# A change to a kernel

A Trainium2 kernel in raw Bass. Each change is traced through the code before it is run; then its result is given, and at the end why.

## The inputs

The reference program's inputs, by name, type and shape:

~~~text
L0_attn_x: float32 [1, 2048, 128]
L0_attn_Wq: float32 [128, 128]
L0_attn_Wk: float32 [128, 128]
L0_attn_Wv: float32 [128, 128]
L0_attn_Wo: float32 [128, 128]
L0_attn_gamma: float32 [128]
L0_attn_beta: float32 [128]
L0_ffn_ln1_w: float32 [128]
L0_ffn_ln2_w: float32 [128]
L0_ffn_Wq: float32 [128, 128]
L0_ffn_bq: float32 [128]
L0_ffn_Wk: float32 [128, 32]
L0_ffn_bk: float32 [32]
L0_ffn_Wv: float32 [128, 32]
L0_ffn_bv: float32 [32]
L0_ffn_qn_w: float32 [8]
L0_ffn_kn_w: float32 [8]
L0_ffn_Wg: float32 [8, 8]
L0_ffn_bg: float32 [8]
L0_ffn_Wo: float32 [128, 128]
L0_ffn_bo: float32 [128]
L0_ffn_Wr: float32 [128, 8]
L0_ffn_br: float32 [8]
L0_ffn_W1: float32 [8, 128, 512]
L0_ffn_b1: float32 [8, 512]
L0_ffn_W2: float32 [8, 256, 128]
L0_ffn_b2: float32 [8, 128]
~~~

## The kernel

This version passes the check below. Parts that the changes do not touch are left out, as marked.

~~~python
import numpy as np
from contextlib import ExitStack
import concourse.bass as bass
from concourse import mybir
F32 = mybir.dt.float32
BF16 = mybir.dt.bfloat16
I32 = mybir.dt.int32
U32 = mybir.dt.uint32
ALU = mybir.AluOpType
ACT = mybir.ActivationFunctionType
AX = mybir.AxisListType.X
P = 128
S = 2048
T = S // P
NH, HD = 16, 8
NKV = 4
HG = 4
NA = NH // HG
NG = 2 * NA
CH = 512
NC = S // CH
BPC = CH // P
NE, HID = 8, 256
# ... lines 24 to 32 left out
NT = S // P + NE - 1
ROW = P + 1
YRING = 4
LAG = 2
RING = 8
NBUF = 3
STAGED = 4
SLOT_GROUP = [0, 1, 4, 2, 5, 3, 6, 7]
SLOT_OF = [SLOT_GROUP.index(NA + a) for a in range(NA)]
# ... lines 42 to 45 left out
STEPS = [s for c in range(NC) for s in chunk_steps(c)]
NS = len(STEPS)
N = NS * NG
FIRST = [min(s for s in range(NS) if STEPS[s][0] == c) for c in range(NC)]
LAST = [max(s for s in range(NS) if STEPS[s][0] == c) for c in range(NC)]
DIAGONAL = [s for s in range(NS) if STEPS[s][1][0][0] >= BPC * STEPS[s][0]]
SEQ = [(slot, s) for c in range(NC) for slot in range(2) for s in range(FIRST[c], LAST[c] + 1)]
SEQ += [(slot, s) for slot in range(2, NG) for s in range(NS)]
INDEX = {step: n for n, step in enumerate(SEQ)}
CHUNKS = [(slot, STEPS[s][0]) for slot, s in SEQ if s in LAST]
CHUNK_NO = {chunk: k for k, chunk in enumerate(CHUNKS)}
def at(slot, s):
    return INDEX[slot, s]
def width(s):
    return sum(CH - q0 for kb, q0, col in STEPS[s][1])
def masked(n):
    return 2 * sum(len(STEPS[s][1]) for slot, s in SEQ[:n + 1] if s in DIAGONAL)
def ended(n):
# ... lines 64 to 69 stand in the diff
def item_width(i):
    qb, kc = ITEMS[i]
    return (qb % BPC + 1) * P if kc == qb // BPC else CH
def spread_maxima():
    out = [[] for _ in range(N)]
    for a, (first, end) in enumerate(MAX_SPAN):
        total = sum(width(SEQ[n][1]) + 400 for n in range(first, end))
        work = HG * sum(item_width(i) + 64 for i in range(len(ITEMS)))
# ... lines 78 to 83 stand in the diff
                u += 1
    return out
MAXIMA = spread_maxima()
def unit_number(unit):
    a, item, hh = unit
    return UNITS * a + HG * item + hh
def maxima_at(n):
    u = MAXIMA[n] if n < N else []
# ... lines 92 to 94 left out
def maxima_end(a, c):
    return max(n for n in range(N) for u in MAXIMA[n] if u[0] == a and ITEMS[u[1]][0] // BPC == c)
# ... lines 97 to 101 left out
    FRONT_AT[18 + 4 * c] = [("AV", c)]
PROLOGUE = [("X", 0), ("P", 0), ("P", 1), ("Q", 0), ("K", 0), ("X", 1), ("P", 2), ("P", 3), ("X", 2)]
VALUES_AT = {max(at(slot - 2, NS - 1), at(slot - 1, 0)) + 4: slot for slot in range(2, NG)}
SHIFT_AT = {}
# ... lines 106 to 125 stand in the diff
for j in range(NT + 2):
# ... lines 127 to 134 stand in the diff
    out = []
    ring = [4, 5, 7, 0, 1, 2, 3, 6]
    for i, w in enumerate(PROLOGUE):
        out.append((w, ring[i % 8], "A" if w[0] == "X" else "D"))
    free = 0
    for n in range(END):
        if n == 0:
            for bank in (0, 1, 2, 3):
                out.append((("scores", bank), bank, None))
        if n == LAG:
            out.append((("values", 0), 6, None))
        parts = maxima_at(n)
        for u in (*parts[0], *parts[1]):
            out.append((("unit", unit_number(u)), 4 + unit_number(u) % 2, "M"))
        if ended(n - LAG - 1) is not None:
            out.append((("turn", ended(n - LAG - 1)), 7, "D"))
        for u in parts[2]:
            out.append((("unit", unit_number(u)), 4 + unit_number(u) % 2, "M"))
        for name, k in works(n):
            if name == "M":
                if k < NT:
                    out.append((("up", k), 4, "D"))
                if 1 <= k <= NT:
                    out.append((("ut", k - 1), 5, "A"))
                if k >= 2:
                    out.append((("y", k - 2), 7, "D"))
            elif (name, k) in [w for ws in FRONT_AT.values() for w in ws]:
                out.append(((name, k), (4, 5, 7)[free % 3], "A" if name in ("X", "AV") else "D"))
                free += 1
            else:
                out.append(((name, k), 7, "A" if name in ("O", "G", "H", "E", "L") else "D"))
# ... lines 166 to 170 left out
READ = {r: {key: i for i, key in enumerate([k for k, b, x in USES if x == r])} for r in ("A", "D")}
def before_use():
    out, last = {}, {}
    for key, bank, reader in USES:
        out[key] = last.get(bank)
        last[bank] = key
# ... lines 177 to 181 left out
L_WA, L_WO, L_WG, L_BO, L_WR, L_BR = 0, 512, 640, 768, 896, 904
# ... lines 183 to 185 left out
def build(nc, x, front, late, const, W1, W2, b1, b2, out):
    with ExitStack() as ctx:
        def sb(name, shape, dt=F32):
            return ctx.enter_context(nc.sbuf_tensor(name, shape, dt))
        def sem(name):
            return ctx.enter_context(nc.semaphore(name))
        XN = sb("XN", [P, T, P])
        QA = sb("QA", [P, NBUF, NC, HG, CH], BF16)
        KA = sb("KA", [P, NBUF, NC, HG, CH], BF16)
        PR = sb("PR", [P, RING, 2, CH])
# ... lines 196 to 198 left out
        AOF = sb("AOF", [P, T, ROW])
# ... lines 200 to 203 left out
        LAT = sb("LAT", [P, NL])
# ... lines 205 to 217 left out
        HS = sb("HS", [P, 3, BPC * 20])
# ... lines 219 to 226 left out
        CNT = sb("CNT", [P, 4, NE])
        POSF = sb("POSF", [P, T])
        POS = sb("POS", [P, T], U32)
        EIDF = sb("EIDF", [P, NT])
        EID = sb("EID", [P, NT], I32)
        YIF = sb("YIF", [P, NT])
# ... lines 233 to 239 left out
        SPARE = CON[:, K_SPARE:K_SPARE + NT]
        TILE = CON[:, K_TILE:K_TILE + NT]
# ... lines 242 to 244 left out
        WA = LAT[:, L_WA:L_WA + 4 * P].rearrange("p (a n) -> p a n", a=4)
# ... lines 246 to 248 left out
        def flat(stack, b, dt=F32):
            f = stack[:, b, :, :, :].rearrange("p c h s -> p (c h s)")
            return f.bitcast(F32) if dt is F32 else f
        q2, k2 = flat(QA, 2), flat(KA, 2)
        RT = q2[:, 0:640].rearrange("p (t h d) -> p t h d", t=BPC, h=NH + NKV)
        HSQ = q2[:, 640:1280].rearrange("p (t h d) -> p t h d", t=BPC, h=NH + NKV)
        TMP = q2[:, 1280:1920].rearrange("p (a t h d) -> p a t h d", a=2, t=BPC, h=NH + NKV)
# ... lines 256 to 259 left out
        SP3 = [flat(s, 2, BF16)[:, half + i * PARTS * CH:half + (i + 1) * PARTS * CH]
               .rearrange("p (i n) -> p i n", i=PARTS) for s in (QA, KA) for i in range(2)]
        KS3 = flat(QA, 2, BF16)[:, half + 2 * PARTS * CH:half + 2 * PARTS * CH + 2 * PARTS * P]\
# ... lines 263 to 269 left out
        H2T = AOF
# ... lines 271 to 273 left out
        EQ = vf[:, P:P + NT * NE].rearrange("p (j e) -> p j e", j=NT)
        LG = vx[:, 0:4 * T * NE].rearrange("p (a t e) -> p a t e", a=4, t=T)
        TE = vx[0:PARTS * NE, 4 * T * NE:4 * T * NE + NT * P // 2].bitcast(BF16).rearrange("p (j n) -> p j n", j=NT)
        W1S = flat(QA, 2).rearrange("p (e n) -> p e n", e=NE)
        W2S = flat(KA, 2)[:, 0:2048].rearrange("p (e m n) -> p e m n", e=NE, m=2)
        XG = flat(KA, 2)[:, 2048:2048 + 3 * CH].rearrange("p (a n) -> p a n", a=3)
        XS = flat(QA, 0)[:, 0:NT * ROW].rearrange("p (t n) -> p t n", t=NT)
        k0 = flat(KA, 0)
        LNO = k0[:, 0:2 * CH].rearrange("p (a t n) -> p a t n", a=2, t=BPC)
        LNT = k0[:, 1024:1024 + S]
        SG = FC[:, 0, :].rearrange("p (a n) -> p a n", a=2)
        UA = FC[:, 1, :].rearrange("p (a n) -> p a n", a=2)
# ... lines 286 to 296 stand in the diff
        KPF = [nc.dram_tensor(f"k_shared_{c}", [PARTS, NKV, HD, CH], BF16, kind="Internal").ap() for c in range(NC)]
        XGD = nc.dram_tensor("expert_tokens", [NT * P, ROW], F32, kind="Internal").ap()
        YD = nc.dram_tensor("expert_outputs", [S + NT * P, P], F32, kind="Internal").ap()
        s_x = [sem(f"x_loaded_{c}") for c in range(NC)]
# ... lines 301 to 303 left out
        s_v = sem("vector_chain")
# ... lines 305 to 335 left out
        s_ex = sem("probabilities_ready")
# ... lines 337 to 339 left out
        s_pv = sem("value_products_done")
# ... lines 341 to 351 left out
        s_zd = sem("expert_tokens_zeroed")
# ... lines 353 to 357 left out
        s_h2 = sem("ffn_tile_normed")
        s_oh = sem("onehot_ready")
        s_cb = sem("tile_counts_ready")
        s_pos = sem("places_ready")
        s_eid = sem("tile_experts_ready")
        s_mv = sem("tokens_moved")
        s_xs = sem("expert_tokens_loaded")
# ... lines 365 to 367 left out
        s_y = [sem(f"expert_output_stored_{a}") for a in range(YRING)]
        s_yl = [sem(f"expert_outputs_loaded_{c}") for c in range(NC)]
        s_xr = sem("x_reloaded")
        s_v4 = sem("first_variances_ready")
        s_d4 = sem("first_deviations_inverted")
        s_ln = sem("ln_operand_ready")
        s_lt = sem("layernorm_turned")
# ... lines 375 to 380 stand in the diff
            engine.wait_ge(s_fl, FILL[key] + 1)
        def read(engine, key):
            sems = {"A": s_ra, "D": s_rd}
            engine.wait_ge(sems[READER[key]], READ[READER[key]][key] + 1)
# ... lines 385 to 392 left out
        def _(sp):
            xv = x[0].rearrange("(t p) n -> p t n", p=P)
            sp.dma_start(XN[:, 0:4, :], xv[:, 0:4, :]).then_inc(s_x[0], 16)
            sp.dma_start(CON[:, :], const).then_inc(s_kc, 16)
            for c in range(1, NC):
                sp.dma_start(XN[:, 4 * c:4 * c + 4, :], xv[:, 4 * c:4 * c + 4, :]).then_inc(s_x[c], 16)
# ... lines 399 to 402 left out
            def constant_shift(b):
                for i in range(2):
                    sp.dma_start(QA[STACK + i:STACK + i + 1, b, :, :, :].rearrange("p c h (t s) -> p (c h t) s", s=P),
# ... lines 406 to 413 left out
            def load(slot, c):
                b, g = slot % NBUF, SLOT_GROUP[slot]
                for j in range(PARTS):
                    sp.dma_start(QA[r * j:r * (j + 1), b, c, :, :].rearrange("p h s -> p (h s)"),
                                 QP[c][j, g].rearrange("d h s -> d (h s)").unsqueeze(1)
                                 .broadcast_to([HD, PARTS, HG * CH])).then_inc(s_st[b][c], 16)
                for j in range(PARTS):
                    if g < NKV:
# ... lines 422 to 434 left out
            def store_first(c, isk):
                m = NC + 2 * c + isk
                sp.wait_ge(s_lo, 2 * NC + 2 * c + isk + 1)
                dst = KPA[c][:, 0:NA] if isk else QP[c][:, NA:NG]
# ... lines 439 to 459 left out
            def shift(k):
                a, c = k // NC, k % NC
                b, n = SLOT_OF[a] % NBUF, HG * BPC
                read(sp, ("T", k))
                for i in range(2):
                    sp.dma_start(QA[STACK + i:STACK + i + 1, b, c, :, :].rearrange("p h (t s) -> p (h t) s", s=P),
                                 MROW[i * n:(i + 1) * n, k % 2, :]).then_inc(s_sh[b][c], 16)
            def event(name, k):
                if name == "load":
                    sp.wait_ge(s_sc, 2 * (at(k - NBUF, NS - 1) + 1))
                    for c in range(NC):
                        load(k, c)
                    if k == FFN_SLOT:
# ... lines 473 to 475 left out
                if name == "biases":
# ... lines 477 to 480 left out
                    sp.dma_start(XGD.rearrange("(j p) n -> p j n", p=P),
                                 ZERO[:, :].unsqueeze(1).broadcast_to([P, NT, ROW])).then_inc(s_zd, 16)
                if name == "experts":
                    sp.wait_ge(s_sc, 2 * at(FFN_SLOT + 1, 0))
                    sp.dma_start(W1S, W1).then_inc(s_moe, 16)
                    sp.dma_start(W2S, W2).then_inc(s_moe, 16)
                if name == "tokens":
# ... lines 488 to 508 stand in the diff
                sp.dma_start(ov[:, 4 * c:4 * c + 4, :], RS[:, 4 * c:4 * c + 4, :]).then_inc(s_out, 16)
            sp.wait_ge(s_out, 16 * NC)
        @block.gpsimd
        def _(gp):
            n_links = [0]
            def link(ins):
                n_links[0] += 1
                ins.then_inc(s_g, 1)
                gp.wait_ge(s_g, n_links[0])
            gp.memset(MHALF[:, :], -0.5).then_inc(s_half, 1)
            gp.memset(ONEB[:, :], 1.0).then_inc(s_1b, 1)
            for b in range(2):
                link(gp.memset(VA[:, b, :, :, :].rearrange("p t h n -> p (t h) n"), 0.0))
                gp.memset(VA[:, b, :, :, HD:HD + 1].rearrange("p t h n -> p (t h) n"), 1.0).then_inc(s_vz, 1)
            gp.wait_ge(s_half, 1)
            gp.wait_ge(s_vz, 2)
            def power(out_, in_, n, ready, number, done):
                gp.wait_ge(ready, number)
                gp.tensor_tensor(out_, in_, MHALF[:, 0:n], ALU.pow).then_inc(done, 1)
            def tiles(c):
                return slice(BPC * c, BPC * (c + 1))
            def rstd(c):
                power(ST[:, 1, tiles(c)], ST[:, 0, tiles(c)], BPC, s_var, c + 1, s_rstd)
            def rms(c):
                power(ST[:, 3, tiles(c)], ST[:, 2, tiles(c)], BPC, s_ms, c + 1, s_rms)
            def rope_second(c):
                qk = QKV[:, c % 2, :, 0:160].rearrange("p t (h d) -> p t h d", d=HD)
                r2, tmp = RT[:, :, :, H2:HD], TMP[:, 1, :, :, :]
                cos = FRC[:, F_COS:F_COS + T * H2].rearrange("p (t n) -> p t n", t=T)[:, tiles(c), :]
                sin = FRC[:, F_SIN:F_SIN + T * H2].rearrange("p (t n) -> p t n", t=T)[:, tiles(c), :]
                shape = [P, BPC, NH + NKV, H2]
                read(gp, ("P", 2 * c + 1))
                if c >= 1:
                    gp.wait_ge(s_qk, c)
                link(gp.tensor_tensor(r2, qk[:, :, :, 0:H2], sin.unsqueeze(2).broadcast_to(shape), ALU.mult))
                link(gp.tensor_tensor(tmp, qk[:, :, :, H2:HD], cos.unsqueeze(2).broadcast_to(shape), ALU.mult))
                gp.tensor_tensor(r2, r2, tmp, ALU.add).then_inc(s_r2, 1)
            def keep_values(c):
                v = QKV[:, c % 2, :, 160:192]
                for b in range(2):
                    gp.tensor_copy(VA[:, b, tiles(c), :, 0:HD],
                                   v[:, :, b * HD:(b + 1) * HD].unsqueeze(2).broadcast_to([P, BPC, HG, HD]))\
                      .then_inc(s_va, 1)
                gp.tensor_copy(VF[:, tiles(c), :], v).then_inc(s_vf, 1)
            def build_values(slot):
                g = SLOT_GROUP[slot]
                gp.wait_ge(s_pv, at(slot - 2, NS - 1) + 1)
                dst = VA[:, slot % 2, :, :, 0:HD]
                if g < NKV:
                    gp.wait_ge(s_vf, NC)
                    src = VF[:, :, g * HD:(g + 1) * HD].unsqueeze(2).broadcast_to([P, T, HG, HD])
                else:
                    read(gp, ("AV", NC - 1))
                    src = VXA[:, :, (g - NA) * 32:(g - NA + 1) * 32].rearrange("p t (h d) -> p t h d", h=HG)
                gp.tensor_copy(dst, src).then_inc(s_va, 1)
            def masks(n):
                s = SEQ[n][1]
                for p in range(2):
                    gp.wait_ge(s_ex, 2 * n + p + 1)
                    for kb, q0, col0 in STEPS[s][1]:
                        v = PR[:, (2 * n + p) % RING, :, col0:col0 + P]
                        gp.affine_select(out=v, in_=v, compare_op=ALU.is_ge, fill=0.0, base=0,
# ... lines 571 to 581 left out
            keep_values(1)
            def biased(c):
                filled(gp, ("X", NC - 1))
                gp.wait_ge(s_lc, 16)
# ... lines 586 to 592 stand in the diff
                if n == 1:
                    rope_second(2)
                    rms(3)
                    keep_values(2)
# ... lines 597 to 599 left out
                if n == 20:
                    link(gp.memset(ZERO[:, :], 0.0))
                    gp.sem_inc(s_zz, 1)
                if n in VALUES_AT:
                    build_values(VALUES_AT[n])
                if n in (30, 32, 34, 36):
                    biased((30, 32, 34, 36).index(n))
                for o, ws in FFN_AT.items():
# ... lines 608 to 621 stand in the diff
                for w, j in MOE_AT.get(n, ()):
                    if w == "M" and j >= 2:
                        i = j - 2
                        if i == 0:
                            gp.wait_ge(s_yi, 1)
                        read(gp, ("y", i))
                        gp.indirect_dma_start(YD, bass.IndirectOffsetOnAxis(YI[:, i:i + 1], 0), YS[:, i % YRING, :], None)\
                          .then_inc(s_y[i % YRING], 16)
        @block.scalar
        def _(act):
            act.dma_start(FRC[:, :], front).then_inc(s_fc, 16)
            def turned(c):
                filled(act, ("X", c))
                act.activation(XTF[:, c * CH:(c + 1) * CH], PS[:, BANK["X", c], :], ACT.Copy).then_inc(s_ra, 1)
            def squares(c):
                read(act, ("P", 2 * c + 1))
# ... lines 638 to 641 left out
            def first_part(n):
                key, dst, factor = source(n)
                filled(act, key)
# ... lines 645 to 652 left out
                act.activation(dst[:, 0, :], PS[:, BANK[key], 0:w], ACT.Copy, scale=factor).then_inc(s_hi, 1)
# ... lines 654 to 663 left out
            def values_first(c):
                filled(act, ("AV", c))
                act.wait_ge(s_lo, 2 * NC)
                act.activation(VXA[:, BPC * c:BPC * (c + 1), :].rearrange("p t (g d) -> p t g d", d=HD),
                               PS[:, BANK["AV", c], :].rearrange("p (t d g) -> p t g d", t=BPC, d=HD), ACT.Copy)\
                   .then_inc(s_ra, 1)
            def work(name, k):
                key = (name, k)
                bank = PS[:, BANK[key], :] if key in BANK else None
# ... lines 673 to 686 left out
                if name == "O":
                    filled(act, key)
                    if k >= 1:
                        filled(act, ("W", k - 1))
                    act.activation(O1T, bank, ACT.Copy).then_inc(s_ra, 1)
                if name == "G":
                    filled(act, key)
                    if k >= 1:
                        act.wait_ge(s_gt, k)
                    act.activation(GE, bank, ACT.Tanh, bias=HBG, scale=0.5).then_inc(s_ra, 1)
                if name == "W":
                    read(act, key)
                    if k >= 1:
                        act.wait_ge(s_m2, k)
                    act.activation(SQX, XN[:, BPC * k:BPC * (k + 1), :].rearrange("p t n -> p (t n)"), ACT.Square)\
                       .then_inc(s_q2, 1)
                if name == "H":
                    filled(act, key)
                    if k >= 1:
                        filled(act, ("R", k - 1))
                    act.activation(XTC, bank, ACT.Copy, scale=col(C_LN2)).then_inc(s_ra, 1)
                if name == "E":
                    filled(act, key)
                    if k >= 3:
                        filled(act, ("up", BPC * (k - 2) - 1))
                    w = P * min(BPC, NT - BPC * k)
                    act.activation(XG[:, k % 3, 0:w], bank[:, 0:w], ACT.Copy, scale=col(C_LN2)).then_inc(s_ra, 1)
                if name == "L":
                    filled(act, key)
                    act.activation(LNT[:, k * CH:(k + 1) * CH], bank, ACT.Identity, bias=HBETA, scale=HGAMMA)\
                       .then_inc(s_ra, 1)
                if name == "M":
                    if k < NT:
                        filled(act, ("up", k))
                        if k >= 2:
                            read(act, ("up", k - 2))
                        act.activation(SG[:, k % 2, :], PS[:, 4, HID:2 * HID], ACT.Tanh, scale=0.5).then_inc(s_us, 1)
                    if 1 <= k <= NT:
                        i = k - 1
                        filled(act, ("ut", i))
                        if i >= 2:
                            filled(act, ("y", i - 2))
                        act.activation(UT[:, i % 2, :], PS[:, 5, 0:2 * P], ACT.Copy, scale=0.5).then_inc(s_ra, 1)
            for n in range(END):
                for p in range(2):
                    if n < N:
                        if n >= RING // 2:
                            act.wait_ge(s_pv, n - RING // 2 + 1)
                        act.wait_ge(s_sc, 2 * n + p + 1)
                        if n == 0 and p == 0:
                            act.wait_ge(s_const, 1)
# ... lines 738 to 748 stand in the diff
                before = BEFORE_USE[key]
                if before is None:
                    return
                if before[0] == "unit":
                    pe.wait_ge(s_mr, before[1] + 1)
                elif READER[before] in ("A", "D"):
                    read(pe, before)
            def turn_xn(c):
                pe.wait_ge(s_xn, c + 1)
                for i in range(BPC):
                    last = pe.transpose(PS[:, BANK["X", c], i * P:(i + 1) * P], XN[:, BPC * c + i, :], ID)
                last.then_inc(s_fl, 1)
            def project(k):
                c = k // 2
                read(pe, ("X", c))
                pe.wait_ge(s_wn, 1)
                for i in range(2):
                    t = 2 * k + i
                    last = pe.matmul(PS[:, BANK["P", k], i * 192:(i + 1) * 192], XTF[:, t * P:(t + 1) * P], WN[:, :],
                                     start=True, stop=True)
                last.then_inc(s_fl, 1)
            def turn_q(c):
                pe.wait_ge(s_qk, c + 1)
                for i in range(BPC):
                    last = pe.transpose(PS[:, BANK["Q", c], i * P:(i + 1) * P],
                                        RQ[:, i, :], ID)
                last.then_inc(s_fl, 1)
            def turn_k(c):
                pe.transpose(PS[:, BANK["K", c], 0:P],
                             RK, ID).then_inc(s_fl, 1)
            def max_unit(unit):
# ... lines 780 to 785 left out
                bank = PS[:, 4 + u % 2, :]
# ... lines 787 to 789 left out
                for r in range(0, P, STRIP):
                    q = qb % BPC * P + r
                    last = pe.matmul(bank[r:r + STRIP, 0:w], QA[0:STACK, b, c, hh, q:q + STRIP],
# ... lines 793 to 801 left out
            def scores(n, p):
# ... lines 803 to 808 left out
                else:
                    pe.wait_ge(s_ex, 2 * (n - 1) + p + 1)
                if p == 0 and s == FIRST[c]:
                    loaded(slot, c)
                    pe.wait_ge(s_one, 16 * (2 if slot < 2 else 3))
                    if ffn:
                        pe.wait_ge(s_cs, 32 * (2 if slot < FFN_SLOT else 3))
# ... lines 816 to 827 left out
            def values(n):
# ... lines 829 to 837 left out
                pe.wait_ge(s_ex, 2 * n + 2)
# ... lines 839 to 845 left out
                last.then_inc(s_pv, 1)
# ... lines 847 to 852 left out
            experts = []
            def expert(j):
                if j < NT:
                    if j == 0:
                        pe.wait_ge(s_eid, 1)
# ... lines 858 to 885 left out
            def work(name, k):
# ... lines 887 to 905 left out
                if name == "AV":
                    for i in range(BPC):
                        t = BPC * k + i
                        last = pe.matmul(bank[:, i * P:(i + 1) * P], XTF[:, t * P:(t + 1) * P], WA[:, 2, :],
# ... lines 910 to 915 left out
                if name == "O":
                    read(pe, ("turn", CHUNK_NO[FFN_SLOT, k]))
                    for i in range(BPC):
                        last = pe.transpose(bank[:, i * P:(i + 1) * P], AOF[:, BPC * k + i, 0:P], ID)
                    last.then_inc(s_fl, 1)
                if name == "G":
                    read(pe, ("O", k))
                    pe.matmul(bank, LAT[:, L_WG:L_WG + P], O1T, start=True, stop=True).then_inc(s_fl, 1)
                if name == "W":
# ... lines 925 to 930 left out
                if name == "H":
                    pe.wait_ge(s_h2, k + 1)
                    for i in range(BPC):
                        last = pe.transpose(bank[:, i * P:(i + 1) * P], H2T[:, BPC * k + i, 0:P], ID)
                    last.then_inc(s_fl, 1)
                if name == "R":
                    read(pe, ("H", k))
# ... lines 938 to 941 left out
                if name == "N":
# ... lines 943 to 945 left out
                if name == "B":
# ... lines 947 to 950 left out
                if name == "E":
                    pe.wait_ge(s_xs, 16)
                    for i in range(min(BPC, NT - BPC * k)):
                        last = pe.transpose(bank[:, i * P:(i + 1) * P], XS[:, BPC * k + i, 0:P], ID)
                    last.then_inc(s_fl, 1)
                if name == "L":
                    pe.wait_ge(s_ln, k + 1)
# ... lines 958 to 963 stand in the diff
                work(name, k)
            for n in range(END):
                parts = maxima_at(n)
                for p in range(2):
                    if n < N:
# ... lines 969 to 971 left out
                if 0 <= n - LAG < N:
                    values(n - LAG)
                if ended(n - LAG - 1) is not None:
                    turn(ended(n - LAG - 1))
                for unit in parts[2]:
# ... lines 977 to 990 stand in the diff
            def link(ins):
                n_links[0] += 1
                ins.then_inc(s_v, 1)
                dve.wait_ge(s_v, n_links[0])
            def tiles(c):
                return slice(BPC * c, BPC * (c + 1))
# ... lines 997 to 1003 left out
            def statistics(c):
                dve.wait_ge(s_x[c], 16)
                moments(lambda t: XN[:, t, :], c)
                dve.tensor_scalar(ST[:, 0, tiles(c)], MV[:, tiles(c), 1], 1e-5, None, ALU.add).then_inc(s_var, 1)
            def normed(c):
                dve.wait_ge(s_rstd, c + 1)
                for t in range(BPC * c, BPC * (c + 1)):
                    last = dve.tensor_scalar(XN[:, t, :], XN[:, t, :], MV[:, t, 0:1], ST[:, 1, t:t + 1],
                                             ALU.subtract, ALU.mult)
                last.then_inc(s_xn, 1)
                link(dve.tensor_tensor(ST[:, 2, tiles(c)], ST[:, 1, tiles(c)], ST[:, 1, tiles(c)], ALU.mult))
                link(dve.tensor_tensor(ST[:, 2, tiles(c)], ST[:, 2, tiles(c)], MV[:, tiles(c), 1], ALU.mult))
                dve.tensor_scalar(ST[:, 2, tiles(c)], ST[:, 2, tiles(c)], 1e-6, None, ALU.add).then_inc(s_ms, 1)
            def evict(c):
# ... lines 1018 to 1022 left out
                for i in range(BPC):
                    k = 2 * c + i // 2
                    if i % 2 == 0:
                        filled(dve, ("P", k))
                    last = dve.scalar_tensor_tensor(QKV[:, c % 2, i, :],
                                                    PS[:, BANK["P", k], i % 2 * 192:(i % 2 + 1) * 192],
                                                    ST[:, 3, BPC * c + i:BPC * c + i + 1], FRC[:, F_B:F_B + 192],
                                                    ALU.mult, ALU.add)
                    if i % 2:
                        last.then_inc(s_rd, 1)
            def rope_first(c):
                qk = QKV[:, c % 2, :, 0:160].rearrange("p t (h d) -> p t h d", d=HD)
                r1, tmp = RT[:, :, :, 0:H2], TMP[:, 0, :, :, :]
                cos = FRC[:, F_COS:F_COS + T * H2].rearrange("p (t n) -> p t n", t=T)[:, tiles(c), :]
                sin = FRC[:, F_SIN:F_SIN + T * H2].rearrange("p (t n) -> p t n", t=T)[:, tiles(c), :]
                shape = [P, BPC, NH + NKV, H2]
                read(dve, ("P", 2 * c + 1))
# ... lines 1040 to 1055 left out
            def head_norm(c):
# ... lines 1057 to 1059 left out
                scale = HS[:, 1, :].rearrange("p (t h) -> p t h", t=BPC)
# ... lines 1061 to 1068 left out
            def remainder(n):
# ... lines 1070 to 1074 left out
                dve.scalar_tensor_tensor(RES[:, n % 2, 0:w], PS[:, BANK[key], 0:w], factor, dst[:, 0, :],
                                         ALU.mult, ALU.subtract).then_inc(s_res, 1)
# ... lines 1077 to 1088 left out
            dve.tensor_scalar(WN[:, :], FRC[:, F_W:F_W + 192], col(C_LN1), None, ALU.mult).then_inc(s_wn, 1)
# ... lines 1090 to 1103 left out
            dve.tensor_scalar(KNS, col(C_KN), SCALE, None, ALU.mult).then_inc(s_const, 1)
# ... lines 1105 to 1121 left out
            dve.tensor_scalar(WOH, WOH, 0.5, None, ALU.mult).then_inc(s_const, 1)
            def max_unit(unit):
# ... lines 1124 to 1127 left out
                dve.reduce_max(MP[:, BPC * (HG * (qb // BPC) + hh) + qb % BPC, kc:kc + 1],
                               PS[:, 4 + u % 2, 0:item_width(item)], AX).then_inc(s_mr, 1)
            def shift_parts(k):
# ... lines 1131 to 1134 left out
                if k >= 1:
                    filled(dve, ("T", k - 1))
# ... lines 1137 to 1141 left out
            def copy_out(k):
                slot, c = CHUNKS[k]
                dve.wait_ge(s_pv, at(slot, LAST[c]) + 1)
                if k >= 2:
                    filled(dve, ("turn", k - 2))
                dve.tensor_copy(OT[:, k % 2, :], PS[:, 6, :]).then_inc(s_oe, 1)
            def normalise(k):
                slot, c = CHUNKS[k]
                g = SLOT_GROUP[slot]
                filled(dve, ("turn", k))
                o = PS[:, 7, :].rearrange("p (k h n) -> p k h n", k=BPC, h=HG)
                dve.reciprocal(RL[:, k % 2, :, :], o[:, :, :, HD]).then_inc(s_rl, 1)
                dve.wait_ge(s_rl, k + 1)
                if g < NKV:
                    dst = AOF[:, tiles(c), g * 32:(g + 1) * 32]
                else:
                    dst = AOA[:, tiles(c), (g - NA) * 32:(g - NA + 1) * 32]
                dve.tensor_tensor(dst.rearrange("p t (h d) -> p t h d", h=HG), o[:, :, :, 0:HD],
                                  RL[:, k % 2, :, :].unsqueeze(3).broadcast_to([P, BPC, HG, HD]), ALU.mult)\
                   .then_inc(s_rd, 1)
            def router():
# ... lines 1163 to 1167 left out
                link(dve.tensor_tensor(LG[:, 2, :, :], LG[:, 1, :, :], rank, ALU.mult))
# ... lines 1169 to 1171 left out
            def places(bank):
                count, tiles_, first, end = (CNT[:, a, :] for a in range(4))
# ... lines 1174 to 1177 left out
                link(dve.tensor_reduce(tiles_, more, AX, ALU.add))
                before = LG[:, 2, 0:NE, :]
                link(dve.tensor_tensor(before, tiles_.unsqueeze(1).broadcast_to([P, NE, NE]), BEFORE, ALU.mult))
                link(dve.tensor_reduce(first, before, AX, ALU.add))
                link(dve.tensor_tensor(end, first, tiles_, ALU.add))
                link(dve.tensor_scalar(first, first, float(P), None, ALU.mult))
                dve.tensor_tensor(LG[:, 0, :, :], bank[:, 0:T * NE].rearrange("p (t e) -> p t e", t=T),
                                  first.unsqueeze(1).broadcast_to([P, T, NE]), ALU.add).then_inc(s_rd, 1)
                read(dve, ("B", 0))
# ... lines 1187 to 1192 stand in the diff
                link(dve.tensor_scalar(EIDF[:, :], EIDF[:, :], float(NE - 1), None, ALU.min))
                link(dve.tensor_copy(EID[:, :], EIDF[:, :]))
                r = PARTS * NE
                link(dve.tensor_tensor(EQ[0:r], EIDF[0:r, :].unsqueeze(2).broadcast_to([r, NT, NE]),
                                       TILE[0:r, 0:NE].unsqueeze(1).broadcast_to([r, NT, NE]), ALU.is_equal))
                link(dve.tensor_tensor(EQ[0:r], EQ[0:r], OWN.unsqueeze(1).broadcast_to([r, NT, NE]), ALU.mult))
                link(dve.tensor_reduce(YIF[0:r, :], EQ[0:r], AX, ALU.add))
# ... lines 1200 to 1205 stand in the diff
                link(dve.tensor_tensor(YIF[:, :], YIF[:, :], number, ALU.add))
                link(dve.tensor_scalar(YIF[:, :], YIF[:, :], -1.0, None, ALU.add))
                dve.tensor_copy(YI[:, :], YIF[:, :]).then_inc(s_yi, 1)
            def work(name, k):
                key = (name, k)
                bank = PS[:, BANK[key], :] if key in BANK else None
# ... lines 1212 to 1224 left out
                if name == "T":
                    filled(dve, key)
# ... lines 1227 to 1231 left out
                if name == "W":
                    filled(dve, key)
                    dve.wait_ge(s_xb, NC)
                    xn = XN[:, tiles(k), :].rearrange("p t n -> p (t n)")
                    dve.tensor_tensor(xn, bank, xn, ALU.add).then_inc(s_rd, 1)
                if name == "R":
                    filled(dve, key)
                    dve.tensor_tensor(LG[:, 0, tiles(k), :], bank[:, 0:BPC * NE].rearrange("p (t e) -> p t e", t=BPC),
                                      LAT[:, L_BR:L_BR + NE].unsqueeze(1).broadcast_to([P, BPC, NE]), ALU.add)\
                       .then_inc(s_rd, 1)
                    if k == NC - 1:
                        read(dve, key)
                        router()
                if name == "N":
                    filled(dve, key)
                    dve.tensor_copy(CB, bank[:, 0:1].broadcast_to([P, P])).then_inc(s_rd, 1)
                    read(dve, key)
                    dve.sem_inc(s_cb, 1)
                if name == "B":
                    filled(dve, key)
                    places(bank)
                if name == "M":
                    if k < NT:
                        dve.wait_ge(s_us, k + 1)
                        if k >= 2:
                            filled(dve, ("ut", k - 2))
                        dve.scalar_tensor_tensor(UA[:, k % 2, :], SG[:, k % 2, :], 1.0, PS[:, 4, 0:HID],
                                                 ALU.add, ALU.mult).then_inc(s_rd, 1)
                    if k >= 2:
                        i = k - 2
                        filled(dve, ("y", i))
                        if i >= YRING:
# ... lines 1264 to 1274 stand in the diff
                        dve.tensor_scalar(ST[:, 6, tiles(k)], ST[:, 6, tiles(k)], 1.0 / P, 1e-6, ALU.mult, ALU.add)\
                           .then_inc(s_m2, 1)
                for w, k in FFN_AT.get(n - 3, ()):
                    if w == "W":
                        dve.wait_ge(s_r6, k + 1)
# ... lines 1280 to 1290 stand in the diff
                    for i in range(BPC):
                        t = BPC * k + i
# ... lines 1293 to 1298 stand in the diff
                    parts_at.setdefault(maxima_end(a, c), []).append(NC * a + c)
            for n in range(END):
                parts = maxima_at(n)
                for unit in (*parts[0], *parts[1]):
                    max_unit(unit)
                if ended(n - LAG) is not None:
                    copy_out(ended(n - LAG))
                if ended(n - LAG - 1) is not None:
                    normalise(ended(n - LAG - 1))
                for unit in parts[2]:
                    max_unit(unit)
                for k in parts_at.get(n, ()):
                    shift_parts(k)
# ... lines 1312 to 1317 stand in the diff
                    link(dve.tensor_tensor(BF, BF, BP[:, 0, :], ALU.subtract))
                    link(dve.tensor_copy(BP[:, 1, :], BF))
# ... lines 1320 to 1339 stand in the diff
        'L0_ffn_bv', 'L0_ffn_qn_w', 'L0_ffn_kn_w', 'L0_ffn_Wg', 'L0_ffn_bg', 'L0_ffn_Wo', 'L0_ffn_bo',
        'L0_ffn_Wr', 'L0_ffn_br', 'L0_ffn_W1', 'L0_ffn_b1', 'L0_ffn_W2', 'L0_ffn_b2']
def rope_tables():
    inv = (np.float32(1.0) / np.float32(10000.0) ** (np.arange(0, HD, 2, dtype=np.float32) / np.float32(HD)))
    f = np.arange(S, dtype=np.float32)[:, None] * inv.astype(np.float32)[None, :]
# ... lines 1345 to 1373 left out
def pack_const():
# ... lines 1375 to 1386 left out
    a[:, K_SPARE:K_SPARE + NT] = P * np.arange(NT)[None, :] + p[:, None] + S + 1
    a[:, K_TILE:K_TILE + NT] = np.arange(NT)[None, :]
# ... lines 1389 to 1391 left out
def kernel(**inputs):
# ... lines 1393 to 1401 left out
    for name, a in named:
        arrays[f"in_{name}"] = a
        args.append(nc.dram_tensor(f"in_{name}", a.shape, mybir.dt.from_np(a.dtype), kind="ExternalInput").ap())
# ... lines 1405 to 1408 left out
~~~

## The check

Each version is built for the chip and then run in the instruction-level simulator with its race detector on. The run must end, and the outputs must be finite and agree with the reference within bounds. A version can fail by a data race, a semaphore race, a deadlock, NaN or inf, wrong values, a read of memory that it has not written, or a refusal by the build. The simulator fills memory that was never written with NaN and refuses most reads of bytes that still belong to an earlier tile. The race detector takes semaphore waits and drains, with what follows from them, as order. Queue order serves between TensorE's matmuls and transposes, except in the row-tile case below; on another engine it does not order a compute instruction's write after an earlier compute instruction's read, whatever the distance. It also counts as data races, when nothing orders them, two engines on one PSUM bank and 32-partition quadrant, reads included; two matmuls from different row tiles of one tiling mode into one bank and quadrant; and two Pool instructions in which different Q7 cores both read or both write the same 16 partitions, the cores being counted from each operand's start partition. A wait on an engine's compute instruction covers its earlier compute instructions. Most reads of SBUF or PSUM bytes last written under another tensor's name are refused, padding included.

## Change 1, to the kernel above

~~~diff
--- before.py
+++ after.py
@@ -64,6 +64,18 @@
     if 0 <= n < N and SEQ[n][1] in LAST:
         return CHUNK_NO[SEQ[n][0], LAST.index(SEQ[n][1])]
     return None
+FFN_SLOT = SLOT_GROUP.index(NKV - 1)
+FFN_AT = {}
+for k in range(NC):
+    n = at(FFN_SLOT, LAST[k]) + LAG + 2
+    for name, later in (("O", 0), ("G", 2), ("W", 5), ("H", 9), ("R", 11)):
+        FFN_AT.setdefault(n + later, []).append((name, k))
+ROUTED = n + 11
+FFN_AT[ROUTED + 2] = [("N", 0)]
+FFN_AT[ROUTED + 4] = [("B", 0)]
+SCATTER = ROUTED + 5
+MOE0 = at(NG - 1, 8)
+HOLD = (ROUTED + 1, ROUTED + 5)
 ITEMS = [(qb, kc) for qb in range(T) for kc in range(qb // BPC + 1)]
 UNITS = len(ITEMS) * HG
 MAX_SPAN = [(34, at(2, 13)), (at(2, 14), at(4, 5)), (at(4, 6), at(5, 23)), (at(5, 24), at(7, 5))]
@@ -78,6 +90,8 @@
         u = done = own = 0
         for n in range(first, end):
             own += width(SEQ[n][1]) + 400
+            if n in HOLD:
+                continue
             while u < UNITS and (n == end - 1 or done * total < own * work):
                 out[n].append((a, u // HG, u % HG))
                 done += item_width(u // HG) + 64
@@ -106,20 +120,6 @@
 for a in range(NA):
     for c in range(NC):
         SHIFT_AT.setdefault(maxima_end(a, c) + 2, []).append(("T", NC * a + c))
-FFN_SLOT = SLOT_GROUP.index(NKV - 1)
-FFN_AT = {}
-for k in range(NC):
-    n = at(FFN_SLOT, LAST[k]) + LAG + 3
-    FFN_AT[n] = [("O", k)]
-    FFN_AT[n + 2] = [("G", k)]
-    FFN_AT[n + 5] = [("W", k)]
-    FFN_AT[n + 8] = [("H", k)]
-    FFN_AT[n + 10] = [("R", k)]
-ROUTED = n + 10
-FFN_AT[ROUTED + 2] = [("N", 0)]
-FFN_AT[ROUTED + 4] = [("B", 0)]
-SCATTER = ROUTED + 6
-MOE0 = at(NG - 1, 8)
 MOE_AT = {}
 for k in range((NT + BPC - 1) // BPC):
     MOE_AT.setdefault(MOE0 - 3 + 4 * k, []).append(("E", k))
@@ -127,8 +127,9 @@
     MOE_AT.setdefault(MOE0 + j, []).append(("M", j))
 LN_AT = {}
 for k in range(NC):
-    LN_AT.setdefault(at(NG - 1, LAST[k]) + LAG + 4, []).append(("L", k))
+    LN_AT.setdefault(at(NG - 1, LAST[k]) + LAG + 7, []).append(("L", k))
 END = N + LAG + 8
+PROJECT_AT = {at(NG - 1, NS - 2): 0, at(NG - 1, NS - 1): 1}
 def works(n):
     return [w for table in (FRONT_AT, SHIFT_AT, FFN_AT, LN_AT, MOE_AT) for w in table.get(n, ())]
 def bank_uses():
@@ -286,11 +287,9 @@
         UT = FC[:, 2, :].rearrange("p (a n) -> p a n", a=2)
         YS = FC[:, 3, :].rearrange("p (a n) -> p a n", a=YRING)
         XR = VA[:, 0, :, :, :].rearrange("p t h n -> p t (h n)")
-        prf = PR[:, :, :, :].rearrange("p a b c -> p (a b c)")
-        YN = prf[:, 0:S].rearrange("p (t n) -> p t n", t=T)
-        TH = prf[:, S:2 * S].rearrange("p (t n) -> p t n", t=T)
-        G2 = prf[:, 2 * S:3 * S].rearrange("p (t n) -> p t n", t=T)
-        RS = prf[:, 3 * S:4 * S].rearrange("p (t n) -> p t n", t=T)
+        YN = AOF[:, :, 0:P]
+        TH = flat(QA, 2)[:, 0:S].rearrange("p (t n) -> p t n", t=T)
+        RS = flat(QA, 2)[:, S:2 * S].rearrange("p (t n) -> p t n", t=T)
         PS = ctx.enter_context(nc.psum_tensor("PS", [P, 8, CH], F32))
         QP = [nc.dram_tensor(f"q_parts_{c}", [PARTS, NG, HD, HG, CH], BF16, kind="Internal").ap() for c in range(NC)]
         KPA = [nc.dram_tensor(f"k_parts_{c}", [PARTS, NA, HD, HG, CH], BF16, kind="Internal").ap() for c in range(NC)]
@@ -375,6 +374,8 @@
         s_so = sem("first_attention_projected")
         s_f = sem("ffn_out_ready")
         s_fs = sem("ffn_tanh_ready")
+        s_g2 = sem("ffn_silu_ready")
+        s_rs = sem("product_ready")
         s_o = sem("result_ready")
         s_out = sem("result_stored")
         def filled(engine, key):
@@ -488,21 +489,21 @@
                     sp.wait_ge(s_mv, 16 * T)
                     sp.wait_ge(s_sc, 2 * (at(NG - 2, LAST[2]) + 1))
                     sp.dma_start(XS, XGD.rearrange("(j p) n -> p j n", p=P)).then_inc(s_xs, 16)
+                if name == "y":
+                    for a in range(YRING):
+                        sp.wait_ge(s_y[a], 16 * ((NT + YRING - 1 - a) // YRING))
+                    yv = YD[0:S].rearrange("(t p) n -> p t n", p=P)
+                    for c in range(NC):
+                        sp.dma_start(YN[:, 4 * c:4 * c + 4, :], yv[:, 4 * c:4 * c + 4, :]).then_inc(s_yl[c], 16)
                 if name == "x":
                     sp.wait_ge(s_pv, at(NG - 1, 0))
                     sp.dma_start(XR, xv).then_inc(s_xr, 16)
             events = [(at(j - NBUF, NS - 1) + 2, "load", j) for j in range(NBUF, NG)]
             events += [(n + 1, "shift", k) for n, ws in SHIFT_AT.items() for _, k in ws]
-            events += [(50, "biases", 0), (at(FFN_SLOT + 1, 2), "experts", 0), (SCATTER + 10, "tokens", 0),
-                       (at(NG - 1, 7), "x", 0)]
+            events += [(50, "biases", 0), (at(FFN_SLOT + 1, 2), "experts", 0), (SCATTER + T + 1, "tokens", 0),
+                       (at(NG - 1, 7), "x", 0), (MOE0 + NT + 2, "y", 0)]
             for _, name, k in sorted(events):
                 event(name, k)
-            for a in range(YRING):
-                sp.wait_ge(s_y[a], 16 * ((NT + YRING - 1 - a) // YRING))
-            sp.wait_ge(s_pv, N)
-            yv = YD[0:S].rearrange("(t p) n -> p t n", p=P)
-            for c in range(NC):
-                sp.dma_start(YN[:, 4 * c:4 * c + 4, :], yv[:, 4 * c:4 * c + 4, :]).then_inc(s_yl[c], 16)
             ov = out[0].rearrange("(t p) n -> p t n", p=P)
             for c in range(NC):
                 sp.wait_ge(s_o, c + 1)
@@ -586,7 +587,7 @@
                 gp.tensor_tensor(XN[:, tiles(c), :], XN[:, tiles(c), :],
                                  LAT[:, L_BO:L_BO + P].unsqueeze(1).broadcast_to([P, BPC, P]), ALU.add).then_inc(s_xb, 1)
             gate_at = {n + 9: k for n, ws in FFN_AT.items() for w, k in ws if w == "O"}
-            first_at = {n: k for n, ws in LN_AT.items() for _, k in ws}
+            first_at = {n - 2: k for n, ws in LN_AT.items() for _, k in ws}
             for n in range(END):
                 if n < N and SEQ[n][1] in DIAGONAL:
                     masks(n)
@@ -608,14 +609,14 @@
                     for w, k in ws:
                         if w == "W" and o + 2 == n:
                             power(ST[:, 7, tiles(k)], ST[:, 6, tiles(k)], BPC, s_m2, k + 1, s_r6)
-                if SCATTER <= n < SCATTER + 8:
-                    for t in (2 * (n - SCATTER), 2 * (n - SCATTER) + 1):
-                        if t == 0:
-                            gp.wait_ge(s_pos, 1)
-                            gp.wait_ge(s_zd, 16)
-                            gp.wait_ge(s_h2, NC)
-                        gp.indirect_dma_start(XGD, bass.IndirectOffsetOnAxis(POS[:, t:t + 1], 0), H2T[:, t, :], None)\
-                          .then_inc(s_mv, 16)
+                if SCATTER <= n < SCATTER + T:
+                    t = n - SCATTER
+                    if t == 0:
+                        gp.wait_ge(s_pos, 1)
+                        gp.wait_ge(s_zd, 16)
+                        gp.wait_ge(s_h2, NC)
+                    gp.indirect_dma_start(XGD, bass.IndirectOffsetOnAxis(POS[:, t:t + 1], 0), H2T[:, t, :], None)\
+                      .then_inc(s_mv, 16)
                 if n in first_at:
                     k = first_at[n]
                     power(ST[:, 5, tiles(k)], ST[:, 4, tiles(k)], BPC, s_v4, k + 1, s_d4)
@@ -738,11 +739,14 @@
                         w = width(SEQ[n][1])
                         act.activation(PR[:, (2 * n + p) % RING, :, 0:w], PS[:, 2 * p:2 * p + 2, 0:w], ACT.Exp)\
                            .then_inc(s_ex, 1)
+                if n == at(NG - 1, NS - 1):
+                    filled(act, ("up", NT - 1))
+                    for c in range(NC):
+                        act.wait_ge(s_f, c + 1)
+                        act.activation(TH[:, 4 * c:4 * c + 4, :], XN[:, 4 * c:4 * c + 4, :], ACT.Tanh, scale=0.5)\
+                           .then_inc(s_fs, 1)
                 for name, k in works(n):
                     work(name, k)
-            for c in range(NC):
-                act.wait_ge(s_f, c + 1)
-                act.activation(TH[:, 4 * c:4 * c + 4, :], XN[:, 4 * c:4 * c + 4, :], ACT.Tanh, scale=0.5).then_inc(s_fs, 1)
         @block.tensor
         def _(pe):
             def free(key):
@@ -958,6 +962,13 @@
                     for i in range(BPC):
                         last = pe.transpose(bank[:, i * P:(i + 1) * P], LNO[:, k % 2, i, :], ID)
                     last.then_inc(s_fl, 1)
+            def project_first(c, bank):
+                read(pe, ("L", c))
+                for i in range(BPC):
+                    t = BPC * c + i
+                    last = pe.matmul(PS[:, bank, i * P:(i + 1) * P], LNT[:, t * P:(t + 1) * P], WA[:, 3, :],
+                                     start=True, stop=True)
+                last.then_inc(s_so, 1)
             pe.wait_ge(s_kc, 16)
             pe.wait_ge(s_cast, 2)
             for name, k in PROLOGUE:
@@ -977,14 +988,13 @@
                     max_unit(unit)
                 for name, k in works(n):
                     work(name, k)
-            pe.wait_ge(s_ex, 2 * N)
-            for c in range(NC):
-                read(pe, ("L", c))
-                for i in range(BPC):
-                    t = BPC * c + i
-                    last = pe.matmul(PS[:, c, i * P:(i + 1) * P], LNT[:, t * P:(t + 1) * P], WA[:, 3, :],
-                                     start=True, stop=True)
-                last.then_inc(s_so, 1)
+                if n in PROJECT_AT:
+                    c = PROJECT_AT[n]
+                    read(pe, ("ut" if c else "up", NT - 1))
+                    project_first(c, 4 + c)
+            for c in (2, 3):
+                pe.wait_ge(s_ex, 2 * N)
+                project_first(c, c - 2)
         @block.vector
         def _(dve):
             n_links = [0]
@@ -1187,6 +1197,8 @@
                 link(dve.tensor_tensor(LG[:, 0, :, :], LG[:, 0, :, :], LG[:, 3, :, :], ALU.mult))
                 link(dve.tensor_reduce(POSF[:, :], LG[:, 0, :, :], AX, ALU.add))
                 dve.tensor_copy(POS[:, :], POSF[:, :]).then_inc(s_pos, 1)
+            def tile_experts():
+                end = CNT[:, 3, :]
                 link(dve.tensor_tensor(EQ, TILE.unsqueeze(2).broadcast_to([P, NT, NE]),
                                        end.unsqueeze(1).broadcast_to([P, NT, NE]), ALU.is_ge))
                 link(dve.tensor_reduce(EIDF[:, :], EQ, AX, ALU.add))
@@ -1200,6 +1212,7 @@
                 dve.tensor_copy(TE, YIF[0:r, :].unsqueeze(2).broadcast_to([r, NT, P])).then_inc(s_eid, 1)
             def output_rows():
                 dve.wait_ge(s_xs, 16)
+                dve.wait_ge(s_eid, 1)
                 number = XS[:, :, P]
                 link(dve.tensor_scalar(YIF[:, :], number, 0.0, None, ALU.is_equal))
                 link(dve.tensor_tensor(YIF[:, :], YIF[:, :], SPARE, ALU.mult))
@@ -1264,11 +1277,11 @@
                             dve.wait_ge(s_y[i % YRING], 16 * (i // YRING))
                         dve.tensor_copy(YS[:, i % YRING, :], PS[:, 7, 0:P]).then_inc(s_rd, 1)
             def late(n):
-                for w, k in FFN_AT.get(n - 3, ()):
+                for w, k in FFN_AT.get(n - 2, ()):
                     if w == "G":
                         read(dve, ("G", k))
                         dve.scalar_tensor_tensor(O1T, GE, 1.0, O1T, ALU.add, ALU.mult).then_inc(s_gt, 1)
-                for w, k in FFN_AT.get(n - 1, ()):
+                for w, k in FFN_AT.get(n - 2, ()):
                     if w == "W":
                         dve.wait_ge(s_q2, k + 1)
                         link(dve.tensor_reduce(ST[:, 6, tiles(k)], SQX.rearrange("p (t n) -> p t n", t=BPC), AX, ALU.add))
@@ -1280,11 +1293,11 @@
                         for t in range(BPC * k, BPC * (k + 1)):
                             last = dve.tensor_scalar(H2T[:, t, 0:P], XN[:, t, :], ST[:, 7, t:t + 1], None, ALU.mult)
                         last.then_inc(s_h2, 1)
-                for w, k in LN_AT.get(n + 1, ()):
+                for w, k in LN_AT.get(n + 3, ()):
                     read(dve, ("turn", CHUNK_NO[NG - 1, k]))
                     moments(lambda t: AOA[:, t, :], k)
                     dve.tensor_scalar(ST[:, 4, tiles(k)], MV[:, tiles(k), 1], 1e-5, None, ALU.add).then_inc(s_v4, 1)
-                for w, k in LN_AT.get(n, ()):
+                for w, k in LN_AT.get(n + 1, ()):
                     dve.wait_ge(s_d4, k + 1)
                     if k >= 2:
                         filled(dve, ("L", k - 2))
@@ -1293,6 +1306,10 @@
                         last = dve.tensor_scalar(LNO[:, k % 2, i, :], AOA[:, t, :], MV[:, t, 0:1], ST[:, 5, t:t + 1],
                                                  ALU.subtract, ALU.mult)
                     last.then_inc(s_ln, 1)
+            def silu(c):
+                dve.wait_ge(s_fs, c + 1)
+                dve.scalar_tensor_tensor(TH[:, tiles(c), :], TH[:, tiles(c), :], 1.0, XN[:, tiles(c), :], ALU.add, ALU.mult)\
+                   .then_inc(s_g2, 1)
             parts_at = {}
             for a in range(NA):
                 for c in range(NC):
@@ -1312,6 +1329,14 @@
                 late(n)
                 for name, k in works(n):
                     work(name, k)
+                if n == at(NG - 1, NS - 1):
+                    for c in range(NC):
+                        dve.wait_ge(s_yl[c], 16)
+                        dve.tensor_tensor(XN[:, tiles(c), :], XN[:, tiles(c), :], YN[:, tiles(c), :], ALU.add).then_inc(s_f, 1)
+                if n == N + 1:
+                    silu(0)
+                if n == N + 5:
+                    silu(1)
                 if n == 56:
                     dve.wait_ge(s_bl, 32)
                     link(dve.tensor_copy(BP[:, 0, :], BF))
@@ -1320,20 +1345,20 @@
                     dve.tensor_tensor(BP[:, 2, :], BF, BP[:, 1, :], ALU.subtract).then_inc(s_bp, 1)
                     dve.wait_ge(s_kc, 16)
                     link(dve.tensor_copy(H2T[:, :, P], TOK))
-                if n == MOE0 - 1:
+                if n == MOE0 - 3:
+                    tile_experts()
+                if n == MOE0 - 2:
                     output_rows()
+            for c in (2, 3):
+                silu(c)
             dve.wait_ge(s_xr, 16)
             for c in range(NC):
-                f = XN[:, tiles(c), :]
-                dve.wait_ge(s_yl[c], 16)
-                dve.tensor_tensor(f, f, YN[:, tiles(c), :], ALU.add).then_inc(s_f, 1)
-            for c in range(NC):
-                dve.wait_ge(s_fs, c + 1)
-                link(dve.scalar_tensor_tensor(G2[:, tiles(c), :], TH[:, tiles(c), :], 1.0, XN[:, tiles(c), :],
-                                              ALU.add, ALU.mult))
                 dve.wait_ge(s_so, c + 1)
-                link(dve.tensor_tensor(RS[:, tiles(c), :], PS[:, c, :].rearrange("p (t n) -> p t n", t=BPC),
-                                       G2[:, tiles(c), :], ALU.mult))
+                dve.wait_ge(s_g2, c + 1)
+                bank = (4, 5, 0, 1)[c]
+                dve.tensor_tensor(RS[:, tiles(c), :], PS[:, bank, :].rearrange("p (t n) -> p t n", t=BPC), TH[:, tiles(c), :],
+                                  ALU.mult).then_inc(s_rs, 1)
+                dve.wait_ge(s_rs, c + 1)
                 dve.tensor_tensor(RS[:, tiles(c), :], RS[:, tiles(c), :], XR[:, tiles(c), :], ALU.add).then_inc(s_o, 1)
 _INS = ['L0_attn_x', 'L0_attn_Wq', 'L0_attn_Wk', 'L0_attn_Wv', 'L0_attn_Wo', 'L0_attn_gamma', 'L0_attn_beta',
         'L0_ffn_ln1_w', 'L0_ffn_ln2_w', 'L0_ffn_Wq', 'L0_ffn_bq', 'L0_ffn_Wk', 'L0_ffn_bk', 'L0_ffn_Wv',
~~~

### Trace

1. The hunks in order.
- The `FFN_AT` block moves up. O comes at `LAST+LAG+2`, H at +9, R at +11. `SCATTER` becomes `ROUTED+5` and `HOLD` is new.
- `spread_maxima` skips the steps in `HOLD`.
- The old `FFN_AT` block goes.
- `LN_AT` moves from +4 to +7. `PROJECT_AT` is new.
- `YN` moves to AOF, `TH` and `RS` move to `flat(QA, 2)`, and `G2` goes.
- `s_g2` and `s_rs` are new.
- SP: the YD loads become event "y" without `s_pv >= N`, and "tokens" moves.
- Pool: `first_at` becomes L-2, with one scatter per step.
- Act: the Tanh into TH moves into step N-1.
- PE: `project_first` writes banks 4, 5, 0 and 1.
- DVE: `tile_experts` is split off, a `s_eid` wait is added, the `late` offsets move, `silu` is new, the YN add moves to step N-1, and the tail is rewritten.

2. Numbers. T=16, NC=4, NG=8, NT=23, FFN_SLOT=5, and slot 7 uses QA/KA buffer 1. `chunk_steps` is left out. The constant `at(5, 23)` gives NS≥24. M runs j=0..24 from MOE0=at(7,8), so it ends at local step 32 of slot 7. `END = N + LAG + 8`. The last L sits at N-1+9=N+8, which is below END=N+10.

3. Can step N-1 block on later work? Act runs `filled(act, ("up", 22))` at N-1 before `works(n)`. PE issues up 22 at local step 30. DVE waits `s_yl` at N-1, which needs y 22, copied at local step 32 and scattered by Pool in the same step. DVE places the add after `works(n)`, so NS≥33 suffices there. Act does ut 22 at local step 31, before N-1 when NS≥33. `PROJECT_AT` reads up 22 at NS-2 and ut 22 at NS-1, which the same bound satisfies. With ten causal (chunk, key chunk) pairs and 40 key blocks, some of them merged, NS may be 33 to 40. The deciding lines are left out.

4. Does the added waiting at N-1 form a cycle? Act waits for `s_f`, which DVE raises at its own step N-1. DVE first needs PE work up to N-1. PE's scores(N-1) need `s_ex` of N-2, values(N-3) needs earlier exps, and Act has issued all of these before the Tanh block. SP's "y" event at MOE0+25 is sorted after "x" and the shifts and waits only on `s_y`. The targets are a=0: 16·(26//4)=96 for i=0,4,…,20; a=1: 16·6; a=2: 16·6; a=3: 16·5. All are reached, so no cycle forms.

5. YN overwrites AOF, which is also H2T. Is every earlier access ordered before the DMA?
- The `s_y` completions follow `read(gp, ("y", i))`, PE's expert matmuls, "E", `s_xs`, and SP's `s_mv >= 256`. That covers the scatter reads of H2T.
- The scatters follow `s_h2 >= NC`, which covers the DVE writes.
- PE's H and O transposes precede y in PE order and are covered by `s_fl`.
- In slot 7, g=7, so `normalise` writes AOA and not AOF.

The dropped `s_pv >= N` wait guarded PR, which YN no longer uses. DVE's read follows `s_yl[c]`, and the bytes are written under the name AOF.

6. TH is floats 0..2047 of QA buffer 2, and RS is 2048..4095. The buffer holds 4·4·512 bf16 = 4096 floats, and W1S spans all of it. Can the Tanh overwrite weights still being read? `filled(act, ("up", NT - 1))` covers the last up matmul and all earlier PE work. The RS writes come from DVE after `s_so`, raised by later PE instructions. SP3 and KS3 in that buffer belong to the front phase. Whether bias or down matmuls read QA buffer 2 lies in lines 858–885, which are left out. In any case `s_f` follows y 22, which covers them.

7. Banks 4 and 5 in `project_first`.
- Bank 4's last readers are Act's SG Tanh and DVE's UA instruction for up 22. UA waits on `s_us`, and `read(pe, ("up", 22))` waits on UA.
- Bank 5's last reader is Act's UT copy, which `read(pe, ("ut", 22))` covers.
- The maxima end at at(7,5), and L uses bank 7.

`read(pe, ("L", c))` at N-2 needs L0 and at N-1 needs L1, each at LAST[c]+9. Chunks 2 and 3 follow chunk 1 with about 28 key blocks, which leaves room. Banks 0 and 1 are written after `s_ex >= 2 * N`. DVE reads each bank after `s_so >= c+1`, with increments in order 0..3. The four `start=True` matmuls write disjoint columns and none accumulates. Each DVE product has one PSUM input.

8. XN and TH in the tail. The add on XN follows its earlier readers, the H2T scaling (`s_h2`) and SQX, through the expert chain and the `s_yl` wait. The Tanh waits for `s_f`. `silu` waits for `s_fs >= c+1`, which follows both the Tanh and the add. The RS product waits for `s_g2`, and the final add waits for `s_rs`. Every one of these semaphores has a single incrementing engine. `silu(0)` at N+1 needs only Act's step N-1.

9. FFN offsets, with O=b. G is at b+2, the gate on DVE at b+4, and W at b+5. SQX on Act is at b+5, the DVE reduce at b+7, and Pool's `power` at o+2=b+7. H2T is at b+8 and H at b+9. Does the reduce at b+7 wait on later work? It needs `s_q2` from b+5, so it does not. Pool's `power` waits for DVE's step b+7, and DVE's step b+8 waits for Pool, so the chain runs forward. O(k+1) needs W(k) filled. `setdefault` keeps colliding entries. `copy_out` is at LAST+2 and turn at LAST+3, so O at LAST+4 follows turn.

10. LN offsets. The moments come at L-3=LAST+6, after `normalise` at LAST+3. Pool's `power` is at L-2, LNO at L-1, and the transposes at L. LNT lies in KA buffer 0 at floats 1024..3071. It is written later than before, so its earlier readers have more room.

11. `tile_experts` reads `end` from CNT. `places` writes it with `link`, and the later linked instructions cover it. EQ, TE and YIF are written at MOE0-3, and PE waits for `s_eid`. `output_rows` overwrites YIF, which the TE copy reads immediately before. The new `dve.wait_ge(s_eid, 1)` closes that write-after-read. EQ lives in `vf` and TE in `vx`. If those alias VF and VXA, Pool's last read is `build_values(7)` at at(6,0)+4. The scatter chain later waits only from Pool towards DVE through `s_xs`, at MOE0-2. The order to `tile_experts` comes instead from DVE's `s_pv` waits on slot-7-independent values, and from LG, which `router` already writes in `vx`. The definitions of `vf` and `vx` are left out. Moving these writes later can only add covering waits.

12. Scatter timing. ROUTED=at(5,NS-1)+15 is local step 14 of slot 6. SCATTER is 19, and the scatters run for 16 steps, through local step 34. "tokens" is sorted at 36, which is at or before early slot 7. XS is needed at MOE0-3, local step 5 of slot 7. SP's `s_mv` wait depends on Pool reaching those steps. Slot 7 loads at at(4,NS-1)+2, which is earlier. Shifts for a=3, used by slot 7, come from the span ending at at(7,5), and some of them sort after "tokens". Pool's masks through local step 34 of slot 6 need only slot 6 or chunk 0 of slot 7, whose shift is early in the span. No cycle shows. `HOLD` holds local steps 15 and 19 of slot 6, neither of them `end - 1`, so all units are still emitted. `s_mv` is waited on at its full 256.

13. Weighing. No fault appears in the printed lines. The open points are the value of NS against the expert pipeline's end (step 3) and the aliases of `vf` and `vx`. The riskiest new access is the Tanh write into TH over W1S, closed by `filled(act, ("up", NT - 1))`. Next is YN over AOF, closed by the `s_y` waits. The forecast is a pass, with a data race or a deadlock from unseen lines as the residual risks.

Verdict before the run: it passes the check (chance of passing: 66 in 100).

### Result

The version passed the check. It also gave the right result on a Trainium2 chip.

## Why change 1 passed

A near version failed with a data race:

~~~text
RaceCondition: Single-core race (core 0)
WRITE(YIF) without proper synchronization with prior op READ(YIF) which is DVE instruction #1078, but this WRITE is only synchronized with DVE instructions through #1077.
Prior Instruction I-18691 : DVE TensorCopy wait:S[vector_chain]>=114 out=[dt.bfloat16@VXA_set+1024:[[4096, 24], [1, 2944]]] in=[dt.float32@YIF_set:[[23, 24], [1, 23], [0, 128]]]  update:S[tile_experts_ready]++1
[cut]
~~~

From that version to this one:

~~~diff
--- before.py
+++ after.py
@@ -1213,4 +1213,5 @@
             def output_rows():
                 dve.wait_ge(s_xs, 16)
+                dve.wait_ge(s_eid, 1)
                 number = XS[:, :, P]
                 link(dve.tensor_scalar(YIF[:, :], number, 0.0, None, ALU.is_equal))
~~~

The tightest place is YIF. `tile_experts` now ends at MOE0-3 with `dve.tensor_copy(TE, YIF[0:r, :]...).then_inc(s_eid, 1)`, which is not linked. One step later, `output_rows` overwrites YIF.

The rule is the check's own: outside TensorE, queue order does not order a compute instruction's write after an earlier compute instruction's read. The added `dve.wait_ge(s_eid, 1)` supplies that order.

Without it, the near version raced. I-18691 is that copy: it reads 24 partitions × 23 columns of `YIF_set`, writes 23·128 = 2944 elements per partition and raises `tile_experts_ready`. The write was synchronized through DVE #1077, and the copy is #1078. The message as printed does not name the write; it is likely the `ALU.is_equal` instruction. The `s_xs` wait does not help, because its chain runs back to `s_pos`, which is raised before the copy.

The earlier kernel had the same two accesses, with the copy at ROUTED+4. VectorE's waits on its own later instructions covered it, for example `dve.wait_ge(s_rl, k + 1)` in `normalise` for slot 6's last chunk at at(7, 2). That wait now precedes the copy at at(7, 5).

The Trainium skill's page "VectorE: DVE Perf Modes" reports stale same-engine reads after writes and says nothing of a write after a read. The near version on a chip: not run.

The trace in hindsight. The forecast was right. Step 11 decided it by closing the YIF write-after-read with `dve.wait_ge(s_eid, 1)`. Step 11's last sentence, that moving these writes later "can only add covering waits", holds only towards earlier accesses: towards the later `output_rows`, the move took the covering waits away. Step 13 left that access out of its ranking, although it is the one a run showed racing.

Steps 3, 6 and 11 rested on left-out lines: NS, the expert matmuls, and `vf` and `vx`. Step 11's "immediately before" and its ordering through `s_pv` were guesses.

The pass settles that NS is large enough for the waits at step N-1 and that the aliases are ordered for the checker. The message places TE in `VXA_set`, as step 11 supposed.

To carry over. When a VectorE block is moved close to a later block that rewrites its scratch tile, check its last, unlinked instruction. The later write needs an order from a wait or an explicit drain, for example a wait on that instruction's semaphore, or on a later compute instruction of the same engine, because the waits that used to lie between the two may now come before the moved block.
